# A change to a kernel

A Trainium2 kernel in Tile. Each change is traced through the code before it is run; then its result is given, and at the end why.

## The inputs

From the reference program:

~~~python
kernel_name = 'mk_metaformer_d1_conv_nchw256_43d981'
~~~

The reference program's inputs, by name, type and shape:

~~~text
x: float32 [4, 256, 64, 64]
L0_conv_w_off0: float32 [27, 256, 3, 3]
L0_conv_b_off0: float32 [27]
L0_conv_w0: float32 [256, 256, 3, 3]
L0_conv_b0: float32 [256]
L0_conv_w_off1: float32 [27, 256, 3, 3]
L0_conv_b_off1: float32 [27]
L0_conv_w1: float32 [256, 256, 3, 3]
L0_conv_b1: float32 [256]
L0_conv_w_off2: float32 [27, 256, 3, 3]
L0_conv_b_off2: float32 [27]
L0_conv_w2: float32 [256, 256, 3, 3]
L0_conv_b2: float32 [256]
L0_ffn_gate_w: float32 [256, 8]
L0_ffn_gate_b: float32 [8]
L0_ffn_W1: float32 [8, 256, 512]
L0_ffn_b1: float32 [8, 512]
L0_ffn_W2: float32 [8, 512, 256]
L0_ffn_b2: float32 [8, 256]
~~~

## The kernel

This version passes the check below. Parts that the changes do not touch are left out, as marked.

~~~python
from contextlib import ExitStack, nullcontext
import concourse.bass as bass
import concourse.tile as tile
from concourse import mybir
from concourse.masks import make_identity
from concourse._compat import with_exitstack
F32 = mybir.dt.float32
I32 = mybir.dt.int32
BF16 = mybir.dt.bfloat16
F16 = mybir.dt.float16
AF = mybir.ActivationFunctionType
ALU = mybir.AluOpType
AX = mybir.AxisListType
P = 128
H = W = 64
C = 256
CC = C // P
K = 9
NL = 3
TPB = 4
BLK = P * TPB
NB = H * W // BLK
RPB = BLK // W
J = TPB * K
TR, TC = H + 2, W + 3
Q = 32
NQ = P // Q
E = 8
HID = 512
HC = HID // P
FT_LOG = 8
FT = 1 << FT_LOG
FU = FT // P
GB = 9
LAG = 2
NW = 3
LEAST = 2.0**-30
WINN = CC * (RPB + 2) * W
W1N = CC * HID + HC
W2N = HC * C + C
EPS_C = 1e-6
EPS_T = 1e-5
ROOT_BITS = float(0x5F3759DF)
@with_exitstack
def metaformer_kernel(ctx: ExitStack, tc: tile.TileContext, ins: dict, out: bass.AP):
    Weave(ctx, tc, ins, out).run()
def normalise(nc, pool, src, dst, eps, nm, scalar):
    T = src.shape[1]
    mv = pool.tile([P, T, nc.vector.BN_AGGR_DIM], F32, tag="mv", name=f"mv_{nm}")
    for t in range(T):
        st = pool.tile([P, nc.vector.BN_STATS_DIM], F32, tag="st", name=f"st_{nm}_{t}")
# ... lines 52 to 54 left out
    ve, rs, sq = (
        pool.tile([P, T], F32, tag=tag, name=f"{tag}_{nm}") for tag in ("ve", "rs", "sq")
# ... lines 57 to 61 left out
    for _ in range(3):
# ... lines 63 to 65 left out
    if scalar:
        away = pool.tile([P, T], F32, tag="away", name=f"away_{nm}")
# ... lines 68 to 80 left out
class Group:
    def __init__(self, b, n0, n1):
        self.b, self.n0, self.n1 = b, n0, n1
        self.nm = f"{b}_{n0}"
        self.M = (n1 - n0) * TPB
        self.NU = 2 * self.M + E - 1
        self.NP = (self.NU - E - 1) // FU
        self.NF = self.NP + E + 1
        self.starts = [(self.NF * i + NW - 1) // NW for i in range(NW + 1)]
        self.zt, self.acc, self.gy, self.sums, self.py = {}, [], [], [], None
        self.order = [self.starts[s % NW] + s // NW for s in range(self.NF)]
        assert sorted(self.order) == list(range(self.NF))
    def units(self, f):
        return (FU * f, FU) if f < self.NP else (f + self.NP, 1)
class Lane:
    def __init__(self):
        self.pieces, self.credit = [], 0.0
    def put(self, taps, fn):
        self.pieces.append((taps, fn))
    def pop(self):
        self.pieces.pop(0)[1]()
    def go(self, taps):
        self.credit = self.credit + taps if self.pieces else 0.0
        while self.pieces and self.pieces[0][0] <= self.credit:
            self.credit -= self.pieces[0][0]
            self.pop()
class Weave:
    def __init__(self, ctx, tc, ins, out):
        nc = self.nc = tc.nc
        self.tc = tc
        self.ins = ins
# ... lines 112 to 114 left out
        def pool(name, bufs, **kw):
            return ctx.enter_context(tc.tile_pool(name=name, bufs=bufs, **kw))
        self.cst = pool("cst", 1)
        self.dram = pool("dram", 1, space=bass.MemoryType.DRAM)
        self.wkp = pool("wkp", 1)
        self.plan = pool("plan", 9)
        self.win = pool("win", 2)
        self.wt = pool("wt", 3)
        self.small = pool("small", 1)
        self.big = pool("big", 2)
        self.ffn = pool("ffn", 2)
        self.rt = pool("rt", 1)
        self.rt2 = pool("rt2", 2)
# ... lines 128 to 130 left out
        self.gat = pool("gat", GB)
        self.ps = pool("ps", 3, space=bass.MemoryType.PSUM)
        self.ps1 = pool("ps1", 1, space=bass.MemoryType.PSUM)
        self.routes, self.tiles, self.sums = Lane(), Lane(), Lane()
        self.side, self.plans_side, self.pre_side = [], [], []
        self.last = self.gathered = self.turned = None
        self.starting, self.draining, self.later = True, False, []
        self.parts, self.pairs = [], []
    def constants(self):
        nc, cst, ins = self.nc, self.cst, self.ins
        self.ident = cst.tile([P, P], F32, name="ident")
        make_identity(nc, self.ident)
        self.strips = cst.tile([P, Q], F32, name="strips")
# ... lines 144 to 150 left out
        self.base = cst.tile([P, NB, TPB, K, 2], F32, name="base")
        nc.sync.dma_start(self.base.rearrange("p n t k d -> p (n t k d)"), ins["base"])
        self.wo, self.bo, self.bk = [], [], []
        for l in range(NL):
            queue = nc.sync if l == 0 else nc.gpsimd
            wo = cst.tile([P, K, CC, Q], F32, name=f"wo_{l}")
            queue.dma_start(wo, ins[f"conv_w_off{l}"].rearrange("k (c p) o -> p k c o", p=P))
            bo = cst.tile([P, 1], F32, name=f"bo_{l}")
            queue.dma_start(bo, ins[f"conv_b_off{l}"].rearrange("(o a) -> o a", a=1))
            bk = cst.tile([P, CC], F32, name=f"bk_{l}")
# ... lines 161 to 165 left out
    def room(self, tag, shape, name, gat=True):
        if not (self.starting and gat):
            return self.big.tile([P, *shape], F32, tag=tag, name=name)
        g = self.gat.tile([P, 2, 2, C], F32, tag="g", name=name)
        return g.rearrange("p x s f -> p (x s f)").rearrange("p (a b) -> p a b", a=shape[0])
    def tables_init(self):
        nc = self.nc
        zero = self.big.tile([P, 4 * C], F32, tag="a", name="zero")
        nc.vector.memset(zero, 0.0)
        self.tables = []
        for s in range(4):
            tb = self.dram.tile([TR * TC, 2 * C], F32, name=f"tab_{s}", tag=f"tab_{s}")
# ... lines 178 to 184 left out
    def ffn_constants(self):
        nc, cst, ins = self.nc, self.cst, self.ins
        self.t_dram = [
            [
                self.dram.tile([P, TPB, C], F32, name=f"t_{b}_{n}", tag=f"t_{b}_{n}")
                for n in range(NB)
            ]
            for b in range(self.B)
        ]
        nu = max(g.NU for g in self.groups)
        for g in self.groups:
            g.zd = self.dram.tile([g.M * P, C], F32, name=f"z_{g.nm}", tag=f"z_{g.nm}")
        self.ys = [
            self.dram.tile([nu * P, C], F32, name=f"ys_{i}", tag=f"ys_{i}") for i in range(3)
        ]
        self.gw = cst.tile([P, CC, E], F32, name="gw")
        nc.sync.dma_start(self.gw, ins["gate_w"].rearrange("(c p) e -> p c e", p=P))
        self.gb = cst.tile([P, E], F32, name="gb")
        nc.sync.dma_start(self.gb, ins["gate_b"])
        self.gsum = cst.tile([P, E], F32, name="gsum")
        self.before = cst.tile([P, E, E], BF16, name="before")
# ... lines 206 to 208 left out
        self.ones = cst.tile([P, P], F32, name="ones")
        nc.vector.memset(self.ones, 1.0)
        gp = self.ps.tile([P, E], F32, tag="tp", name="gp")
# ... lines 212 to 216 left out
        self.upper = cst.tile([P, P], F32, name="upper")
        nc.gpsimd.affine_select(
            self.upper, self.ones, pattern=[[1, P]], base=0, channel_multiplier=-1,
            compare_op=ALU.is_gt, fill=0.0,
        )
        self.fresh = {}
        for M in {g.M for g in self.groups}:
            fresh = cst.tile([P, E, M], F32, name=f"fresh_{M}")
            nc.vector.memset(fresh, 1.0)
            nc.vector.memset(fresh[:, :, 0:1], 0.0)
            self.fresh[M] = fresh
        part_i = cst.tile([P, 1], I32, name="part_i")
        nc.gpsimd.iota(part_i, pattern=[[0, 1]], base=0, channel_multiplier=1)
        self.part = cst.tile([P, 1], F32, name="part")
        nc.vector.tensor_copy(self.part, part_i)
        row_i = self.big.tile([P, P], I32, tag="hv", name="row_i")
        nc.gpsimd.iota(row_i, pattern=[[1, P]], base=0, channel_multiplier=0)
        self.row_f = cst.tile([P, P], F32, name="row_f")
        nc.vector.tensor_copy(self.row_f, row_i)
        assert nu <= P
        self.token = {}
        for M in {g.M for g in self.groups}:
            assert M * P // 2 <= 2048
            token = cst.tile([P, M], F32, name=f"token_{M}")
            nc.vector.tensor_scalar(
                token, self.row_f[:, :M], float(P), self.part, ALU.mult, ALU.add
            )
            nc.vector.tensor_scalar(token, token, float(M * P // 2), None, ALU.subtract)
            self.token[M] = token
        self.w = None
    def table(self, l, b):
        return self.tables[2 * (b % 2) + (NL * (b // 2) + l) % 2]
    def window(self, b, n, nm, spare):
        if spare:
            if n % 2 == 0:
                self.spare = self.wt.tile([P, 2, WINN], F32, tag="wt", name=f"win_{nm}")
            w = self.spare[:, n % 2, :].rearrange("p (c r w) -> p c r w", c=CC, w=W)
        else:
            w = self.win.tile([P, CC, RPB + 2, W], F32, tag=f"win{b % 2}", name=f"win_{nm}")
        if n == 0:
            self.nc.vector.memset(w[:, :, 0, :], 0.0)
        if n == NB - 1:
            self.nc.vector.memset(w[:, :, RPB + 1, :], 0.0)
        return w
# ... lines 261 to 275 left out
    def store_table(self, l, b, n, w):
        nc = self.nc
        nm = f"{l}_{b}_{n}"
        vv = w.rearrange("p c r w -> p c (r w)")
        for t0 in range(0, TPB, 2):
            yield
            hv = self.big.tile([P, 2, C], F32, tag="hv", name=f"hv_{nm}_{t0}")
            tp = self.ps.tile([P, 2, C], F32, tag="tp", name=f"tpv_{nm}_{t0}")
# ... lines 284 to 290 left out
            self.enter(l, b, RPB * n + 2 * t0, hv)
    def enter(self, l, b, row, hv):
        v = self.table(l, b).rearrange("(r c) f -> r c f", c=TC)
        last = 2 * hv.shape[1] - 1
        for d in range(2):
            for s in range(2):
                r0 = row + d + 1 - s
                self.nc.sync.dma_start(
                    v[r0 : r0 + last : 2, 1 : W + 1, s * C : (s + 1) * C].rearrange(
                        "t x f -> x t f"
                    ),
                    hv[d * W : (d + 1) * W, :, :],
                )
    def off_block(self, l, b, n, w):
        nc = self.nc
        nm = f"{l}_{b}_{n}"
        po = self.ps1.tile([P, BLK], F32, tag="po", name=f"po_{nm}")
# ... lines 308 to 316 left out
        for m, (ky, kx, c, r0, r1) in enumerate(terms):
# ... lines 318 to 327 left out
        om = self.small.tile([P, BLK], F32, tag="om", name=f"om_{nm}")
        nc.scalar.activation(om, po, AF.Identity, bias=self.bo[l])
        yield
        pm = self.ps.tile([P, TPB, 3 * K], F32, tag="tp", name=f"pm_{nm}")
# ... lines 332 to 339 left out
        def small(tag, shape=(P, J, 2), dt=F32):
            return self.small.tile(list(shape), dt, tag=tag, name=f"{tag}_{nm}")
        idx = self.plan.tile([P, J], I32, tag=f"idx{b % 2}", name=f"idx_{nm}")
        cf = self.plan.tile([P, J, 3], F32, tag=f"cf{b % 2}", name=f"cf_{nm}")
# ... lines 344 to 362 left out
        up = small("pi")
# ... lines 364 to 374 left out
        first = small("pf")
        nc.vector.tensor_scalar(first, nfr, 1.0, LEAST, ALU.add, ALU.max)
        inv = small("pi")
# ... lines 378 to 382 left out
    def pre_block(self, b, n, wins, spare, spill=0):
        nc = self.nc
        nm = f"pre_{b}_{n}"
# ... lines 386 to 390 left out
        for t0 in range(0, TPB, 2):
            tp = self.ps.tile([P, 2, C], F32, tag="tp", name=f"tp_{nm}_{t0}")
# ... lines 393 to 410 left out
        for t0 in range(0, TPB, 2):
            tp = self.ps.tile([P, CC, 2 * P], F32, tag="tp", name=f"tp2_{nm}_{t0}")
# ... lines 413 to 424 left out
    def load_tap(self, l, k, i):
        wk = self.wkp.tile([P, CC, C], F32, tag=f"wk_{k}", name=f"wk_{i}_{k}")
        (self.nc.sync if i else self.nc.gpsimd).dma_start(
            wk, self.ins[f"conv_w{l}"][k].rearrange("(c p) o -> p c o", p=P)
        )
        self.wk[k] = wk
    def main_block(self, i, n, wins):
        l, b = self.stages[i][:2]
        plan = self.plans.pop((l, b, n))
        for k in range(K):
            for t0 in range(0, TPB, 2):
                ss = self.samples(i, n, k, t0, plan)
                self.pairs.append((i, n, k, t0, wins, ss))
                if len(self.pairs) > LAG:
                    self.turn()
            self.step(k, self.stages[i][3] - self.stages[i][2] == 1)
            self.pump()
    def samples(self, i, n, k, t0, plan):
# ... lines 443 to 445 left out
        for t in (t0, t0 + 1):
            j = t * K + k
            g = self.gat.tile([P, 2, 2, C], F32, tag="g", name=f"g_{i}_{n}_{j}")
# ... lines 449 to 458 left out
            s = self.smp.tile([P, C], F32, tag="s", name=f"s_{i}_{n}_{j}")
# ... lines 460 to 465 left out
    def turn(self):
        nc = self.nc
        i, n, k, t0, wins, ss = self.pairs.pop(0)
        nm = f"{i}_{n}_{k}"
        if t0 == 0:
            self.sT = self.smT.tile([P, CC, BLK], F32, tag="sT", name=f"sT_{nm}")
        tp = self.ps.tile([P, CC, 2 * P], F32, tag="tp", name=f"tp_{nm}_{t0}")
# ... lines 473 to 482 left out
    def share(self):
        nc = self.nc
        i, n, k, o, sT, wins = self.parts.pop(0)
        if k == 0 and o == 0:
            self.acc = self.ps1.tile([P, CC, BLK], F32, tag="acc", name=f"acc_{i}_{n}")
# ... lines 488 to 498 left out
    def finish(self, i, n, k, wins):
        nc = self.nc
        l, b, _, n1 = self.stages[i]
        nm = f"{i}_{n}"
# ... lines 503 to 512 left out
        else:
            r = self.big.tile([P, CC, BLK], F32, tag="a", name=f"r_{nm}")
# ... lines 515 to 522 left out
    def tokens(self, b, n, r):
        nc = self.nc
        nm = f"tok_{b}_{n}"
        grp = next(g for g in self.groups if g.b == b and g.n0 <= n < g.n1)
        if n == grp.n0:
            grp.cw = self.rt2.tile([P, 2, grp.M], F32, tag="cw", bufs=3, name=f"cw_{grp.nm}")
            grp.rk = self.rt2.tile([P, E, grp.M], F32, tag="rk", name=f"rk_{grp.nm}")
        xc = self.big.tile([P, CC, BLK], F32, tag="a", name=f"xr_{nm}")
        nc.sync.dma_start(xc, self.x[b, :, :, n * BLK : (n + 1) * BLK])
        yield
        with self.after(self.last):
            nc.vector.tensor_tensor(r, r, xc, ALU.add)
        yield
        tok = self.big.tile([P, TPB, C], F32, tag="b", name=f"t_{nm}")
        z = self.big.tile([P, TPB, C], F32, tag="b", name=f"z_{nm}")
        lg = self.small.tile([P, TPB, E], F32, tag="lg", name=f"lg_{nm}")
        for t0 in range(0, TPB, 2):
            tp = self.ps.tile([P, 2, C], F32, tag="tp", name=f"tp_{nm}_{t0}")
# ... lines 541 to 548 left out
        lp = self.ps.tile([P, TPB, E], F32, tag="tp", name=f"lp_{nm}")
# ... lines 550 to 561 left out
        rest = normalise(nc, self.small, tok, z, EPS_T, nm, False)
        with self.after(self.last):
            mean = next(rest)
            rs = next(rest)
        yield
        with self.after(self.last):
            next(rest, None)
        r0 = (n - grp.n0) * BLK
        nc.sync.dma_start(
            grp.zd[r0 : r0 + BLK, :].rearrange("(t p) c -> p t c", p=P), z
        )
        def small(tag, shape, dt=F32):
            return self.small.tile(list(shape), dt, tag=tag, name=f"{tag}_{nm}")
        yield
        shift = small("pr", (P, TPB, E))
        every = [P, TPB, E]
        nc.vector.tensor_tensor(
            shift,
# ... lines 580 to 597 left out
        pr = small("pr", (P, TPB, E))
        nc.vector.tensor_tensor(pr, lg, sm.unsqueeze(2).to_broadcast([P, TPB, E]), ALU.mult)
        mine = pr.unsqueeze(3).to_broadcast([P, TPB, E, E])
# ... lines 601 to 609 left out
        m0 = (n - grp.n0) * TPB
        rk = grp.rk[:, :, m0 : m0 + TPB].rearrange("p e m -> p m e")
        nc.vector.tensor_reduce(rk, gt, AX.X, ALU.add)
        for i in range(2):
            w = small("lg", (P, TPB, E))
            nc.vector.scalar_tensor_tensor(w, rk, float(i), pr, ALU.is_equal, ALU.mult)
            nc.vector.tensor_reduce(grp.cw[:, i, m0 : m0 + TPB], w, AX.X, ALU.add)
        if n == grp.n1 - 1:
            self.enqueue(grp)
    def route(self, grp):
        nc, M, NF = self.nc, grp.M, grp.NF
        grp.slots = self.rt2.tile([P, 2, M], I32, tag="slots", bufs=3, name=f"slots_{grp.nm}")
        grp.tok = self.rt2.tile([P, grp.NU], I32, tag="tok", name=f"tok_{grp.nm}")
        grp.wrow = self.rt2.tile([P, NF], I32, tag="wrow", name=f"wrow_{grp.nm}")
        def small(tag, shape, dt=F32):
            return self.rt.tile(list(shape), dt, tag=tag, name=f"{tag}_{grp.nm}")
        both = small("r0", (P, E, M))
        nc.vector.tensor_scalar(both, grp.rk, 1.0, None, ALU.is_le)
        rp = self.ps.tile([P, 2, E, M], F32, tag="tp", name=f"rp_{grp.nm}")
        nc.tensor.matmul(rp[:, 0], lhsT=self.upper, rhs=both, start=True, stop=True)
        nc.tensor.matmul(rp[:, 1], lhsT=self.ones, rhs=both, start=True, stop=True)
        tot = small("r1", (P, E, M))
        nc.vector.tensor_copy(tot, rp[:, 1])
        slot = small("r2", (P, E, M))
        nc.vector.tensor_tensor_scan(
            slot.rearrange("p e m -> p (e m)"),
            self.fresh[M].rearrange("p e m -> p (e m)"),
            tot.rearrange("p e m -> p (e m)"),
            0.0, ALU.mult, ALU.add,
        )
        ni = small("ni", (P, E), I32)
        nc.vector.tensor_scalar(ni, slot[:, :, M - 1], float(P - 1), None, ALU.add)
        two = small("two", (P, 2, E), I32)
        nc.vector.tensor_scalar(two[:, 0], ni, FT_LOG, None, ALU.logical_shift_right)
        nc.vector.tensor_scalar(
            two[:, 1], ni, FT_LOG - 1, 1, ALU.logical_shift_right, ALU.bitwise_and
        )
        nt = small("nt", (P, 2, E))
        nc.vector.tensor_copy(nt, two)
        end = small("end", (P, 2, E))
# ... lines 650 to 654 left out
        nc.vector.tensor_scalar(
            base, end[:, 0, E - 1 : E], float(FU), float(FU * grp.NP), ALU.mult, ALU.max
        )
        off = small("off", (P, 2, E))
        nc.vector.tensor_tensor(off, end, nt, ALU.subtract)
        nc.vector.tensor_scalar(off[:, 0], off[:, 0], float(FT), None, ALU.mult)
        nc.vector.tensor_scalar(off[:, 1], off[:, 1], base, float(P), ALU.add, ALU.mult)
        cut = small("cut", (P, E))
        nc.vector.tensor_scalar(cut, nt[:, 0], float(FT), None, ALU.mult)
        nc.vector.tensor_tensor(off[:, 1], off[:, 1], cut, ALU.subtract)
        nc.vector.tensor_tensor(off[:, 1], off[:, 1], off[:, 0], ALU.subtract)
        nc.vector.tensor_scalar(end[:, 0], end[:, 0], float(FU), None, ALU.mult)
        nc.vector.tensor_scalar(end[:, 1], end[:, 1], base, None, ALU.add)
        nc.vector.tensor_tensor(slot, slot, tot, ALU.subtract)
        nc.vector.tensor_tensor(slot, slot, rp[:, 0], ALU.add)
        every = [P, E, M]
        over = small("r1", (P, E, M))
        nc.vector.tensor_tensor(over, slot, cut.unsqueeze(2).to_broadcast(every), ALU.is_ge)
        nc.vector.tensor_tensor(
            over, over, off[:, 1].unsqueeze(2).to_broadcast(every), ALU.mult
        )
        nc.vector.tensor_tensor(slot, slot, over, ALU.add)
        nc.vector.tensor_tensor(
            slot, slot, off[:, 0].unsqueeze(2).to_broadcast(every), ALU.add
        )
        for i in range(2):
            mine = small("r0", (P, E, M))
            nc.vector.scalar_tensor_tensor(
                mine, grp.rk, float(i), slot, ALU.is_equal, ALU.mult
            )
            sf = small("sf", (P, M))
            nc.vector.tensor_reduce(sf, mine.rearrange("p e m -> p m e"), AX.X, ALU.add)
            nc.vector.tensor_copy(grp.slots[:, i, :], sf)
        first = small("first", (P, NF))
        nc.vector.tensor_scalar(first, self.row_f[:, :NF], float(grp.NP), None, ALU.add)
        nc.vector.scalar_tensor_tensor(
            first, self.row_f[:, :NF], float(FU), first, ALU.mult, ALU.min
        )
        ex = small("ex", (P, NF))
        part = small("exv", (P, NF))
        for v in range(2):
            past = small("r1", (P, NF, E))
            nc.vector.tensor_tensor(
                past,
                first.unsqueeze(2).to_broadcast([P, NF, E]),
                end[:, v].unsqueeze(1).to_broadcast([P, NF, E]),
                ALU.is_ge,
            )
            nc.vector.tensor_reduce(part if v else ex, past, AX.X, ALU.add)
        nc.vector.scalar_tensor_tensor(ex, ex, float(E), ex, ALU.is_lt, ALU.mult)
        nc.vector.tensor_tensor(ex, ex, part, ALU.add)
        nc.vector.tensor_scalar(ex, ex, float(E - 1), None, ALU.min)
        rows = small("rows", (P, NF))
        nc.vector.tensor_scalar(rows, ex, float(P), self.part, ALU.mult, ALU.add)
        same = small("same", (P, NF))
        nc.vector.tensor_tensor(same[:, 1:], ex[:, 1:], ex[:, : NF - 1], ALU.is_equal)
        for s in grp.starts[:NW]:
            nc.vector.memset(same[:, s : s + 1], 0.0)
        nc.vector.scalar_tensor_tensor(rows, same, float(E * P), rows, ALU.mult, ALU.add)
        nc.vector.tensor_copy(grp.wrow, rows)
        grp.digits = []
        for v, (op, k) in enumerate(((ALU.bitwise_and, P - 1), (ALU.logical_shift_right, 7))):
            di = small("di", (P, 2, M), I32)
            nc.vector.tensor_scalar(di, grp.slots, k, None, op)
            df = small(f"df{v}", (P, 2, M))
            nc.vector.tensor_copy(df, di)
            grp.digits.append(df)
        grp.inv = self.ps1.tile([P, grp.NU], F32, tag="py", name=f"inv_{grp.nm}")
    def invert(self, grp, m):
        nc = self.nc
        lo, hi = grp.digits
        n = grp.NU
        for i in range(2):
            nm = f"{grp.nm}_{m}_{i}"
            at = self.ffn.tile([P, P], F16, tag="at", name=f"at_{nm}")
            nc.vector.tensor_scalar(at, self.row_f, lo[:, i, m : m + 1], None, ALU.is_equal)
            num = self.ffn.tile([P, n], F16, tag="num", name=f"num_{nm}")
            nc.vector.tensor_scalar(
                num, self.row_f[:, :n], hi[:, i, m : m + 1], self.token[grp.M][:, m : m + 1],
                ALU.is_equal, ALU.mult,
            )
            nc.tensor.matmul(
                grp.inv, lhsT=at, rhs=num,
                start=(m == 0 and i == 0), stop=(m == grp.M - 1 and i == 1),
            )
        if m == grp.M - 1:
            nc.vector.tensor_scalar(
                grp.tok, grp.inv, float(grp.M * P // 2), None, ALU.add
            )
    def fetch(self, grp, step):
        if self.w is None:
            self.w = [
                self.wt.tile([P, 2, WINN], F32, tag="wt", name=f"w_{i}").rearrange(
                    "p a b -> p (a b)"
                )
                for i in range(NW)
            ]
        f = grp.order[step]
        self.nc.gpsimd.indirect_dma_start(
            out=self.w[step % NW][:, : W1N + W2N],
            out_offset=None,
            in_=self.ins["W"],
            in_offset=bass.IndirectOffsetOnAxis(ap=grp.wrow[:, f : f + 1], axis=0),
            bounds_check=E * P - 1,
            oob_is_err=False,
        )
        grp.zt[step] = []
        q, fu = grp.units(f)
        for u in range(fu):
            zt = self.ffn.tile([P, C], F32, tag=f"zt{u}", name=f"zt_{grp.nm}_{f}_{u}")
            j = q + u
            self.nc.gpsimd.indirect_dma_start(
                out=zt,
                out_offset=None,
                in_=grp.zd,
                in_offset=bass.IndirectOffsetOnAxis(ap=grp.tok[:, j : j + 1], axis=0),
            )
            grp.zt[step].append(zt)
    def fetch_next(self, grp, step):
        if step + 1 < grp.NF:
            with self.after(self.gathered):
                self.fetch(grp, step + 1)
    def expert(self, grp, step):
        nc = self.nc
        if step == 0:
            self.fetch(grp, 0)
            yield
        self.products(grp)
        f = grp.order[step]
        nm = f"{grp.nm}_{f}"
        w = self.w[step % NW]
        w1, w2 = w[:, :W1N], w[:, W1N : W1N + W2N]
        zt = grp.zt.pop(step)
        fu = len(zt)
        n = fu * P
        tp = self.ps.tile([P, CC, FT], F32, tag="tp", name=f"ftp_{nm}")
        for u in range(fu):
            for c in range(CC):
                nc.tensor.transpose(
                    tp[:, c, u * P : (u + 1) * P], zt[u][:, c * P : (c + 1) * P], self.ident
                )
        zT = self.ffn.tile([P, CC, FT], F32, tag="zT", bufs=1, name=f"fzT_{nm}")
        nc.scalar.copy(zT[:, :, :n], tp[:, :, :n])
        yield
        self.fetch_next(grp, step)
        hT = []
        for h0 in range(0, HC, 2):
            ph = self.ps1.tile([P, 2, FT], F32, tag="ph", name=f"ph_{nm}_{h0}")
            for h in range(2):
                for c in range(CC):
                    o = c * HID + (h0 + h) * P
                    nc.tensor.matmul(
                        ph[:, h, :n],
                        lhsT=w1[:, o : o + P],
                        rhs=zT[:, c, :n],
                        start=(c == 0),
                        stop=(c == CC - 1),
                    )
            ht = self.ffn.tile([P, 2, FT], F32, tag="hT", bufs=2, name=f"hT_{nm}_{h0}")
            for h in range(2):
                k = CC * HID + h0 + h
                nc.scalar.activation(
                    ht[:, h, :n], ph[:, h, :n], AF.Gelu, bias=w1[:, k : k + 1]
                )
            hT.append(ht)
        yield
        py = self.ps1.tile([P, FU, C], F32, tag="py", name=f"py_{nm}")
        for u in range(fu):
            for h in range(HC):
                nc.tensor.matmul(
                    py[:, u, :],
                    lhsT=hT[h // 2][:, h % 2, u * P : (u + 1) * P],
                    rhs=w2[:, h * C : (h + 1) * C],
                    start=(h == 0),
                    stop=(h == HC - 1),
                )
        grp.py = (f, py, w2)
    def products(self, grp):
# ... lines 833 to 835 left out
        f, py, w2 = grp.py
        grp.py = None
        q, fu = grp.units(f)
        y = self.ffn.tile([P, FU, C], F32, tag="y", bufs=1, name=f"y_{grp.nm}_{f}")
        with self.after(self.last):
            nc.vector.tensor_tensor(
                y[:, :fu],
                py[:, :fu],
                w2[:, HC * C :].unsqueeze(1).to_broadcast([P, fu, C]),
                ALU.add,
            )
        nc.sync.dma_start(
            self.ys[grp.i % 3][q * P : (q + fu) * P, :].rearrange("(u p) c -> p u c", u=fu),
            y[:, :fu],
        )
    def combine_load(self, grp, n, t0):
        a = self.ffn.tile([P, 2, C], F32, tag="c", bufs=3, name=f"ta_{grp.nm}_{n}_{t0}")
        self.nc.sync.dma_start(a, self.t_dram[grp.b][grp.n0 + n][:, t0 : t0 + 2, :])
        grp.acc.append(a)
    def combine_fetch(self, grp, m):
        if grp.last and m % 2 == 0:
            self.free = self.gat.tile([P, 2, 2, C], F32, tag="g", name=f"gy_{grp.nm}_{m}")
        for i in range(2):
            if grp.last:
                g = self.free[:, m % 2, i, :]
            else:
                g = self.gyp.tile([P, C], F32, tag="gy", name=f"gy_{grp.nm}_{m}_{i}")
# ... lines 863 to 873 left out
        nm = f"{grp.nm}_{m}"
# ... lines 875 to 885 left out
    def give(self, grp):
        nc = self.nc
        m, acc = grp.sums.pop(0)
        nm = f"{grp.nm}_{m}"
        tp = self.ps.tile([P, CC, 2 * P], F32, tag="tp", name=f"otp_{nm}")
# ... lines 891 to 898 left out
        o = self.ffn.tile([P, CC, 2 * P], F32, tag="o", bufs=1, name=f"o_{nm}")
        nc.scalar.copy(o, tp)
        p0 = grp.n0 * BLK + m * P
        nc.sync.dma_start(self.out_v[grp.b, :, :, p0 : p0 + 2 * P], o)
    def enqueue(self, grp):
        put = self.routes.put
        put(0, lambda: self.route(grp))
        for m in range(grp.M):
            put(0.5 if m else 3, lambda m=m: self.invert(grp, m))
        put(3, lambda: self.begin(grp))
    def begin(self, grp):
        for step in range(grp.NF):
            gen = self.expert(grp, step)
            pace = grp.pace * grp.units(grp.order[step])[1] / FU
            for _ in range(3 + (step == 0)):
                self.tiles.put(pace / 3, lambda gen=gen: next(gen, None))
        self.tiles.put(grp.pace / 3, lambda: self.products(grp))
        self.tiles.put(3, lambda: self.end(grp))
    def end(self, grp):
        put = self.sums.put
        put(0, lambda: self.combine_load(grp, 0, 0))
# ... lines 920 to 922 left out
        for m in range(grp.M):
            if m % 2 == 0 and m + 2 < grp.M:
                put(0, lambda m=m: self.combine_load(grp, *divmod(m + 2, TPB)))
            if m + ahead < grp.M:
                put(1, lambda m=m: self.combine_fetch(grp, m + ahead))
            put(1, lambda m=m: self.combine(grp, m))
        put(2, lambda: self.give(grp))
    def pump(self):
        for lane in (self.routes, self.tiles, self.sums):
            lane.go(1)
    def aside(self, steps, gen, plan=False, pre=False):
        side = self.plans_side if plan else self.pre_side if pre else self.side
        side.extend([gen] * steps)
    def step(self, k, short):
        for side, taps in (
            (self.plans_side, K), (self.side, 4 if short else K), (self.pre_side, K)
        ):
            for _ in range(-(-len(side) // max(1, taps - k))):
                next(side.pop(0), None)
    def after(self, newest):
        return nullcontext() if newest is None else self.tc.issue_after(newest.ins)
    def settle(self):
        while self.side or self.plans_side or self.pre_side:
            for side in (self.side, self.plans_side, self.pre_side):
                if side:
                    next(side.pop(0), None)
            if self.tiles.pieces:
                self.drain(1)
        self.draining = False
    def drain(self, pieces):
        self.draining = True
        for _ in range(pieces):
            if self.tiles.pieces:
                self.tiles.pop()
        if self.tiles.pieces:
            self.routes.go(pieces / 3)
            self.sums.go(2 * pieces / 3)
        elif self.routes.pieces:
            self.routes.pop()
        elif self.sums.pieces:
            self.sums.pop()
    def run(self):
# ... lines 965 to 970 left out
        beside = {(2, 0): 2, (2, 1): 3}
        last = self.B - 1
        self.groups = [Group(b, 0, NB) for b in range(last)]
        self.groups += [Group(last, 0, NB // 2), Group(last, NB // 2, NB)]
        for i, (g, pace) in enumerate(zip(self.groups, (5.0, 6.0, 2.0, 1.5, 0.0))):
            g.i, g.pace, g.last = i, pace, i + 1 == len(self.groups)
        self.plans = {}
        wins = {}
        pre = [
            self.pre_block(0, n, wins, n // 2 % 2 == 0, spill=n // 4) for n in range(NB)
        ]
        for gen in pre[:3]:
# ... lines 983 to 985 left out
        for n, gen in enumerate(pre):
# ... lines 987 to 998 left out
        rows = {}
        for i, (l, b, n0, n1) in enumerate(self.stages):
# ... lines 1001 to 1020 left out
def kernel(**inputs):
# ... lines 1022 to 1036 left out
    rows = []
# ... lines 1038 to 1052 left out
    ins = {
        k: nc.dram_tensor(f"in_{k}", v.shape, mybir.dt.from_np(v.dtype), kind="ExternalInput").ap()
        for k, v in arrays.items()
    }
    out = nc.dram_tensor("out", arrays["x"].shape, F32, kind="ExternalOutput").ap()
# ... lines 1058 to 1062 left out
~~~

## The check

Each version is built for the chip and then run in the instruction-level simulator with its race detector on. The run must end, and the outputs must be finite and agree with the reference within bounds. A version can fail by a data race, a semaphore race, a deadlock, NaN or inf, wrong values, a read of memory that it has not written, or a refusal by the build. The simulator fills memory that was never written with NaN and refuses most reads of bytes that still belong to an earlier tile. Tile gives a tile its slot at its first write; tiles of one tag take their slots in the order in which the code first writes them, while other ready work may be reordered; a deadlock over slots is found when the kernel is built. The race detector takes semaphore waits and drains, with what follows from them, as order. Queue order serves between TensorE's matmuls and transposes, except in the row-tile case below; on another engine it does not order a compute instruction's write after an earlier compute instruction's read, whatever the distance. It also counts as data races, when nothing orders them, two engines on one PSUM bank and 32-partition quadrant, reads included; two matmuls from different row tiles of one tiling mode into one bank and quadrant; and two Pool instructions in which different Q7 cores both read or both write the same 16 partitions, the cores being counted from each operand's start partition. A wait on an engine's compute instruction covers its earlier compute instructions. Most reads of SBUF or PSUM bytes last written under another tensor's name are refused, padding included.

## Change 1, to the kernel above

~~~diff
--- before.py
+++ after.py
@@ -34,6 +34,7 @@
 GB = 9
 LAG = 2
 NW = 3
+REG = H * W
 LEAST = 2.0**-30
 WINN = CC * (RPB + 2) * W
 W1N = CC * HID + HC
@@ -88,6 +89,7 @@
         self.NF = self.NP + E + 1
         self.starts = [(self.NF * i + NW - 1) // NW for i in range(NW + 1)]
         self.zt, self.acc, self.gy, self.sums, self.py = {}, [], [], [], None
+        self.placed = []
         self.order = [self.starts[s % NW] + s // NW for s in range(self.NF)]
         assert sorted(self.order) == list(range(self.NF))
     def units(self, f):
@@ -132,7 +134,7 @@
         self.ps = pool("ps", 3, space=bass.MemoryType.PSUM)
         self.ps1 = pool("ps1", 1, space=bass.MemoryType.PSUM)
         self.routes, self.tiles, self.sums = Lane(), Lane(), Lane()
-        self.side, self.plans_side, self.pre_side = [], [], []
+        self.side, self.plans_side, self.pre_side, self.place_side = [], [], [], []
         self.last = self.gathered = self.turned = None
         self.starting, self.draining, self.later = True, False, []
         self.parts, self.pairs = [], []
@@ -194,6 +196,13 @@
         nu = max(g.NU for g in self.groups)
         for g in self.groups:
             g.zd = self.dram.tile([g.M * P, C], F32, name=f"z_{g.nm}", tag=f"z_{g.nm}")
+        nought = self.big.tile([P, E * REG // P], F32, tag="a", name="nought")
+        nc.vector.memset(nought, 0.0)
+        self.ids = [
+            self.dram.tile([E * REG, 1], F32, name=f"ids_{i}", tag=f"ids_{i}") for i in range(2)
+        ]
+        for ids in self.ids:
+            nc.gpsimd.dma_start(ids.rearrange("(p a) b -> p (a b)", p=P), nought)
         self.ys = [
             self.dram.tile([nu * P, C], F32, name=f"ys_{i}", tag=f"ys_{i}") for i in range(3)
         ]
@@ -219,12 +228,9 @@
             self.upper, self.ones, pattern=[[1, P]], base=0, channel_multiplier=-1,
             compare_op=ALU.is_gt, fill=0.0,
         )
-        self.fresh = {}
-        for M in {g.M for g in self.groups}:
-            fresh = cst.tile([P, E, M], F32, name=f"fresh_{M}")
-            nc.vector.memset(fresh, 1.0)
-            nc.vector.memset(fresh[:, :, 0:1], 0.0)
-            self.fresh[M] = fresh
+        self.fresh = cst.tile([P, E, TPB], F32, name="fresh")
+        nc.vector.memset(self.fresh, 1.0)
+        nc.vector.memset(self.fresh[:, :, 0:1], 0.0)
         part_i = cst.tile([P, 1], I32, name="part_i")
         nc.gpsimd.iota(part_i, pattern=[[0, 1]], base=0, channel_multiplier=1)
         self.part = cst.tile([P, 1], F32, name="part")
@@ -234,15 +240,12 @@
         self.row_f = cst.tile([P, P], F32, name="row_f")
         nc.vector.tensor_copy(self.row_f, row_i)
         assert nu <= P
-        self.token = {}
-        for M in {g.M for g in self.groups}:
-            assert M * P // 2 <= 2048
-            token = cst.tile([P, M], F32, name=f"token_{M}")
-            nc.vector.tensor_scalar(
-                token, self.row_f[:, :M], float(P), self.part, ALU.mult, ALU.add
-            )
-            nc.vector.tensor_scalar(token, token, float(M * P // 2), None, ALU.subtract)
-            self.token[M] = token
+        self.start = cst.tile([P, E], F32, name="start")
+        nc.vector.tensor_scalar(self.start, self.row_f[:, :E], float(REG), None, ALU.mult)
+        self.token = cst.tile([P, NB * TPB], F32, name="token")
+        nc.vector.tensor_scalar(
+            self.token, self.row_f[:, : NB * TPB], float(P), self.part, ALU.mult, ALU.add
+        )
         self.w = None
     def table(self, l, b):
         return self.tables[2 * (b % 2) + (NL * (b // 2) + l) % 2]
@@ -527,6 +530,9 @@
         if n == grp.n0:
             grp.cw = self.rt2.tile([P, 2, grp.M], F32, tag="cw", bufs=3, name=f"cw_{grp.nm}")
             grp.rk = self.rt2.tile([P, E, grp.M], F32, tag="rk", name=f"rk_{grp.nm}")
+            grp.slot = self.rt2.tile([P, E, grp.M], F32, tag="slot", name=f"slot_{grp.nm}")
+            grp.full = self.rt2.tile([P, E], F32, tag="full", name=f"full_{grp.nm}")
+            nc.vector.tensor_copy(grp.full, self.start)
         xc = self.big.tile([P, CC, BLK], F32, tag="a", name=f"xr_{nm}")
         nc.sync.dma_start(xc, self.x[b, :, :, n * BLK : (n + 1) * BLK])
         yield
@@ -614,6 +620,63 @@
             w = small("lg", (P, TPB, E))
             nc.vector.scalar_tensor_tensor(w, rk, float(i), pr, ALU.is_equal, ALU.mult)
             nc.vector.tensor_reduce(grp.cw[:, i, m0 : m0 + TPB], w, AX.X, ALU.add)
+        self.aside(6, self.place(grp, n), place=True)
+    def place(self, grp, n):
+        nc = self.nc
+        nm = f"{grp.nm}_{n}"
+        m0 = (n - grp.n0) * TPB
+        rk, slot = grp.rk[:, :, m0 : m0 + TPB], grp.slot[:, :, m0 : m0 + TPB]
+        def small(tag, shape, dt=F32):
+            return self.small.tile(list(shape), dt, tag=tag, name=f"{tag}_{nm}")
+        both = small("lg", (P, E, TPB))
+        with self.after(self.last):
+            nc.vector.tensor_scalar(both, rk, 1.0, None, ALU.is_le)
+        yield
+        rp = self.ps.tile([P, 2, E, TPB], F32, tag="tp", name=f"rp_{nm}")
+        with self.after(self.turned):
+            nc.tensor.matmul(rp[:, 0], lhsT=self.upper, rhs=both, start=True, stop=True)
+            nc.tensor.matmul(rp[:, 1], lhsT=self.ones, rhs=both, start=True, stop=True)
+        up = small("rp", (P, 2, E, TPB))
+        nc.scalar.copy(up, rp)
+        yield
+        cs = small("pr", (P, E, TPB))
+        with self.after(self.last):
+            nc.vector.tensor_tensor_scan(
+                cs.rearrange("p e m -> p (e m)"),
+                self.fresh.rearrange("p e m -> p (e m)"),
+                up[:, 1].rearrange("p e m -> p (e m)"),
+                0.0, ALU.mult, ALU.add,
+            )
+        nc.vector.tensor_tensor(slot, cs, up[:, 1], ALU.subtract)
+        nc.vector.tensor_tensor(slot, slot, up[:, 0], ALU.add)
+        nc.vector.tensor_tensor(
+            slot, slot, grp.full.unsqueeze(2).to_broadcast([P, E, TPB]), ALU.add
+        )
+        nc.vector.tensor_tensor(grp.full, grp.full, cs[:, :, TPB - 1], ALU.add)
+        sf = small("sf", (P, 2, TPB))
+        for i in range(2):
+            mine = small("lg", (P, E, TPB))
+            nc.vector.scalar_tensor_tensor(mine, rk, float(i), slot, ALU.is_equal, ALU.mult)
+            nc.vector.tensor_reduce(
+                sf[:, i, :], mine.rearrange("p e m -> p m e"), AX.X, ALU.add
+            )
+        put = self.rt2.tile([P, 2, TPB], I32, tag="put", name=f"put_{nm}")
+        nc.vector.tensor_copy(put, sf)
+        ids, key = self.ids[grp.i % 2], f"place_{grp.nm}"
+        for t in range(TPB):
+            if t % 2 == 0:
+                yield
+            for i in range(2):
+                with self.after(self.gathered):
+                    ins = nc.gpsimd.indirect_dma_start(
+                        out=ids,
+                        out_offset=bass.IndirectOffsetOnAxis(ap=put[:, i, t : t + 1], axis=0),
+                        in_=self.token[:, m0 + t : m0 + t + 1],
+                        in_offset=None,
+                    ).ins
+                self.tc.declare_no_dep(ins, group=key, reason="rows of their own")
+                self.tc.add_to_no_dep_group(key, ins)
+                grp.placed.append(ins)
         if n == grp.n1 - 1:
             self.enqueue(grp)
     def route(self, grp):
@@ -623,22 +686,11 @@
         grp.wrow = self.rt2.tile([P, NF], I32, tag="wrow", name=f"wrow_{grp.nm}")
         def small(tag, shape, dt=F32):
             return self.rt.tile(list(shape), dt, tag=tag, name=f"{tag}_{grp.nm}")
-        both = small("r0", (P, E, M))
-        nc.vector.tensor_scalar(both, grp.rk, 1.0, None, ALU.is_le)
-        rp = self.ps.tile([P, 2, E, M], F32, tag="tp", name=f"rp_{grp.nm}")
-        nc.tensor.matmul(rp[:, 0], lhsT=self.upper, rhs=both, start=True, stop=True)
-        nc.tensor.matmul(rp[:, 1], lhsT=self.ones, rhs=both, start=True, stop=True)
-        tot = small("r1", (P, E, M))
-        nc.vector.tensor_copy(tot, rp[:, 1])
-        slot = small("r2", (P, E, M))
-        nc.vector.tensor_tensor_scan(
-            slot.rearrange("p e m -> p (e m)"),
-            self.fresh[M].rearrange("p e m -> p (e m)"),
-            tot.rearrange("p e m -> p (e m)"),
-            0.0, ALU.mult, ALU.add,
-        )
         ni = small("ni", (P, E), I32)
-        nc.vector.tensor_scalar(ni, slot[:, :, M - 1], float(P - 1), None, ALU.add)
+        with self.after(self.last):
+            nc.vector.scalar_tensor_tensor(
+                ni, grp.full, float(P - 1), self.start, ALU.add, ALU.subtract
+            )
         two = small("two", (P, 2, E), I32)
         nc.vector.tensor_scalar(two[:, 0], ni, FT_LOG, None, ALU.logical_shift_right)
         nc.vector.tensor_scalar(
@@ -659,23 +711,36 @@
         nc.vector.tensor_tensor(off, end, nt, ALU.subtract)
         nc.vector.tensor_scalar(off[:, 0], off[:, 0], float(FT), None, ALU.mult)
         nc.vector.tensor_scalar(off[:, 1], off[:, 1], base, float(P), ALU.add, ALU.mult)
-        cut = small("cut", (P, E))
-        nc.vector.tensor_scalar(cut, nt[:, 0], float(FT), None, ALU.mult)
-        nc.vector.tensor_tensor(off[:, 1], off[:, 1], cut, ALU.subtract)
-        nc.vector.tensor_tensor(off[:, 1], off[:, 1], off[:, 0], ALU.subtract)
         nc.vector.tensor_scalar(end[:, 0], end[:, 0], float(FU), None, ALU.mult)
         nc.vector.tensor_scalar(end[:, 1], end[:, 1], base, None, ALU.add)
-        nc.vector.tensor_tensor(slot, slot, tot, ALU.subtract)
-        nc.vector.tensor_tensor(slot, slot, rp[:, 0], ALU.add)
+        cut = small("cut", (P, E))
+        nc.vector.scalar_tensor_tensor(
+            cut, nt[:, 0], float(FT), self.start, ALU.mult, ALU.add
+        )
+        lie = small("lie", (P, 2, E))
+        nc.vector.tensor_tensor(lie[:, 0], self.start, off[:, 0], ALU.subtract)
+        nc.vector.tensor_tensor(lie[:, 1], cut, off[:, 1], ALU.subtract)
+        rise = small("rise", (P, 2, E))
+        nc.vector.memset(rise, 0.0)
+        nc.vector.tensor_tensor(
+            rise[:, :, : E - 1], lie[:, :, 1:], lie[:, :, : E - 1], ALU.subtract
+        )
+        yield
+        slot = grp.slot
         every = [P, E, M]
         over = small("r1", (P, E, M))
-        nc.vector.tensor_tensor(over, slot, cut.unsqueeze(2).to_broadcast(every), ALU.is_ge)
+        with self.after(self.last):
+            nc.vector.tensor_tensor(
+                over, slot, cut.unsqueeze(2).to_broadcast(every), ALU.is_ge
+            )
+        apart = small("apart", (P, E))
+        nc.vector.tensor_tensor(apart, lie[:, 0], lie[:, 1], ALU.subtract)
         nc.vector.tensor_tensor(
-            over, over, off[:, 1].unsqueeze(2).to_broadcast(every), ALU.mult
+            over, over, apart.unsqueeze(2).to_broadcast(every), ALU.mult
         )
         nc.vector.tensor_tensor(slot, slot, over, ALU.add)
         nc.vector.tensor_tensor(
-            slot, slot, off[:, 0].unsqueeze(2).to_broadcast(every), ALU.add
+            slot, slot, lie[:, 0].unsqueeze(2).to_broadcast(every), ALU.subtract
         )
         for i in range(2):
             mine = small("r0", (P, E, M))
@@ -685,24 +750,26 @@
             sf = small("sf", (P, M))
             nc.vector.tensor_reduce(sf, mine.rearrange("p e m -> p m e"), AX.X, ALU.add)
             nc.vector.tensor_copy(grp.slots[:, i, :], sf)
+        yield
         first = small("first", (P, NF))
         nc.vector.tensor_scalar(first, self.row_f[:, :NF], float(grp.NP), None, ALU.add)
         nc.vector.scalar_tensor_tensor(
             first, self.row_f[:, :NF], float(FU), first, ALU.mult, ALU.min
         )
         ex = small("ex", (P, NF))
-        part = small("exv", (P, NF))
+        num = small("num", (P, NF))
         for v in range(2):
             past = small("r1", (P, NF, E))
-            nc.vector.tensor_tensor(
-                past,
-                first.unsqueeze(2).to_broadcast([P, NF, E]),
-                end[:, v].unsqueeze(1).to_broadcast([P, NF, E]),
-                ALU.is_ge,
-            )
-            nc.vector.tensor_reduce(part if v else ex, past, AX.X, ALU.add)
+            with self.after(self.last):
+                nc.vector.tensor_tensor(
+                    past,
+                    first.unsqueeze(2).to_broadcast([P, NF, E]),
+                    end[:, v].unsqueeze(1).to_broadcast([P, NF, E]),
+                    ALU.is_ge,
+                )
+            nc.vector.tensor_reduce(num if v else ex, past, AX.X, ALU.add)
         nc.vector.scalar_tensor_tensor(ex, ex, float(E), ex, ALU.is_lt, ALU.mult)
-        nc.vector.tensor_tensor(ex, ex, part, ALU.add)
+        nc.vector.tensor_tensor(ex, ex, num, ALU.add)
         nc.vector.tensor_scalar(ex, ex, float(E - 1), None, ALU.min)
         rows = small("rows", (P, NF))
         nc.vector.tensor_scalar(rows, ex, float(P), self.part, ALU.mult, ALU.add)
@@ -712,35 +779,47 @@
             nc.vector.memset(same[:, s : s + 1], 0.0)
         nc.vector.scalar_tensor_tensor(rows, same, float(E * P), rows, ALU.mult, ALU.add)
         nc.vector.tensor_copy(grp.wrow, rows)
-        grp.digits = []
-        for v, (op, k) in enumerate(((ALU.bitwise_and, P - 1), (ALU.logical_shift_right, 7))):
-            di = small("di", (P, 2, M), I32)
-            nc.vector.tensor_scalar(di, grp.slots, k, None, op)
-            df = small(f"df{v}", (P, 2, M))
-            nc.vector.tensor_copy(df, di)
-            grp.digits.append(df)
-        grp.inv = self.ps1.tile([P, grp.NU], F32, tag="py", name=f"inv_{grp.nm}")
-    def invert(self, grp, m):
-        nc = self.nc
-        lo, hi = grp.digits
-        n = grp.NU
-        for i in range(2):
-            nm = f"{grp.nm}_{m}_{i}"
-            at = self.ffn.tile([P, P], F16, tag="at", name=f"at_{nm}")
-            nc.vector.tensor_scalar(at, self.row_f, lo[:, i, m : m + 1], None, ALU.is_equal)
-            num = self.ffn.tile([P, n], F16, tag="num", name=f"num_{nm}")
+        at = small("at", (P, 2))
+        for v in range(2):
+            past = small("past", (P, E))
+            nc.vector.tensor_scalar(past, end[:, v], self.part, None, ALU.is_le)
+            if v == 0:
+                pair = small("pair", (P, 1))
+                nc.vector.tensor_scalar(pair, past[:, E - 1 :], -1.0, 1.0, ALU.mult, ALU.add)
+            nc.vector.tensor_tensor(past, past, rise[:, v], ALU.mult)
+            nc.vector.tensor_reduce(at[:, v : v + 1], past, AX.X, ALU.add)
             nc.vector.tensor_scalar(
-                num, self.row_f[:, :n], hi[:, i, m : m + 1], self.token[grp.M][:, m : m + 1],
-                ALU.is_equal, ALU.mult,
-            )
-            nc.tensor.matmul(
-                grp.inv, lhsT=at, rhs=num,
-                start=(m == 0 and i == 0), stop=(m == grp.M - 1 and i == 1),
-            )
-        if m == grp.M - 1:
-            nc.vector.tensor_scalar(
-                grp.tok, grp.inv, float(grp.M * P // 2), None, ALU.add
-            )
+                at[:, v : v + 1], at[:, v : v + 1], lie[:, v, 0:1], None, ALU.add
+            )
+        row = small("row", (P, 1))
+        nc.vector.tensor_tensor(row, at[:, 0:1], at[:, 1:2], ALU.subtract)
+        nc.vector.scalar_tensor_tensor(row, row, pair, at[:, 1:2], ALU.mult, ALU.add)
+        nc.vector.tensor_scalar(row, row, 1.0 / P, self.part, ALU.mult, ALU.add)
+        line = small("line", (P, 1), I32)
+        nc.vector.tensor_scalar(row, row, 0.0, float(E * REG // P - 1), ALU.max, ALU.min)
+        nc.vector.tensor_copy(line, row)
+        yield
+        lists = small("r0", (P, P))
+        with self.after(self.gathered):
+            ins = nc.gpsimd.indirect_dma_start(
+                out=lists[: grp.NU],
+                out_offset=None,
+                in_=self.ids[grp.i % 2].rearrange("(n a) b -> n (a b)", a=P),
+                in_offset=bass.IndirectOffsetOnAxis(ap=line[: grp.NU, 0:1], axis=0),
+            ).ins
+        for placed in grp.placed:
+            self.tc.add_manual_dep(
+                ins, placed.name,
+                mybir.DependencyInfo(mybir.DependencyClass.Sync, mybir.DependencyReason.DATA),
+                reason="the rows that are read",
+            )
+        grp.placed = []
+        yield
+        tp = self.ps.tile([P, grp.NU], F32, tag="tp", name=f"lists_{grp.nm}")
+        with self.after(self.turned):
+            nc.tensor.transpose(tp, lists[: grp.NU, :], self.ident[: grp.NU, : grp.NU])
+        with self.after(self.last):
+            nc.vector.tensor_scalar(grp.tok, tp, float(M * P - 1), None, ALU.min)
     def fetch(self, grp, step):
         if self.w is None:
             self.w = [
@@ -902,10 +981,10 @@
         nc.sync.dma_start(self.out_v[grp.b, :, :, p0 : p0 + 2 * P], o)
     def enqueue(self, grp):
         put = self.routes.put
-        put(0, lambda: self.route(grp))
-        for m in range(grp.M):
-            put(0.5 if m else 3, lambda m=m: self.invert(grp, m))
-        put(3, lambda: self.begin(grp))
+        gen = self.route(grp)
+        for taps in range(6):
+            put(min(1, taps), lambda: next(gen, None))
+        put(1, lambda: self.begin(grp))
     def begin(self, grp):
         for step in range(grp.NF):
             gen = self.expert(grp, step)
@@ -930,20 +1009,22 @@
     def pump(self):
         for lane in (self.routes, self.tiles, self.sums):
             lane.go(1)
-    def aside(self, steps, gen, plan=False, pre=False):
+    def aside(self, steps, gen, plan=False, pre=False, place=False):
         side = self.plans_side if plan else self.pre_side if pre else self.side
+        side = self.place_side if place else side
         side.extend([gen] * steps)
     def step(self, k, short):
         for side, taps in (
-            (self.plans_side, K), (self.side, 4 if short else K), (self.pre_side, K)
+            (self.plans_side, K), (self.side, 4 if short else K), (self.pre_side, K),
+            (self.place_side, K + k),
         ):
             for _ in range(-(-len(side) // max(1, taps - k))):
                 next(side.pop(0), None)
     def after(self, newest):
         return nullcontext() if newest is None else self.tc.issue_after(newest.ins)
     def settle(self):
-        while self.side or self.plans_side or self.pre_side:
-            for side in (self.side, self.plans_side, self.pre_side):
+        while self.side or self.plans_side or self.pre_side or self.place_side:
+            for side in (self.side, self.plans_side, self.pre_side, self.place_side):
                 if side:
                     next(side.pop(0), None)
             if self.tiles.pieces:
@@ -972,7 +1053,7 @@
         last = self.B - 1
         self.groups = [Group(b, 0, NB) for b in range(last)]
         self.groups += [Group(last, 0, NB // 2), Group(last, NB // 2, NB)]
-        for i, (g, pace) in enumerate(zip(self.groups, (5.0, 6.0, 2.0, 1.5, 0.0))):
+        for i, (g, pace) in enumerate(zip(self.groups, (6.0, 7.5, 2.4, 1.5, 0.0))):
             g.i, g.pace, g.last = i, pace, i + 1 == len(self.groups)
         self.plans = {}
         wins = {}
~~~

### Trace

1. The hunks, in order.
 - `REG = H * W` = 4096; `Group.placed`; a new list `place_side`.
 - ffn_constants: `nought` (pool big, tag "a"), two DRAM tiles `ids_0/1` of [32768, 1], zeroed from the gpsimd queue. `fresh` shrinks to [P, 8, 4]. `token` becomes one [P, 32] tile, and `start` [P, 8] is added.
 - tokens: `grp.slot` and `grp.full` in rt2; `enqueue` moves to the end of a new generator `place`.
 - `place`: pool small tags lg, rp, pr, sf; rt2 tag put; PSUM tag tp; eight scatters per block.
 - `route`: a generator working with absolute slots. New rt tags are lie, rise, apart, num, at, past, pair, row, line. A gather goes into tag r0, and a transpose into tag tp.
 - `invert` and its "py" PSUM tile go; `enqueue`, `aside`, `step`, `settle` and the paces follow.

2. Is every `ids` byte written before it is read? `ids.rearrange("(p a) b -> p (a b)", p=P)` gives [128, 256], and `nought` is [P, 8*4096/128] = [P, 256], set by memset. All 32768 words of both tiles become 0.0 under their own names. `nought` is 1 KiB in tag "a", whose `zero` tile is 4 KiB.

3. The positions in `place`. The rank columns are `m0 = (n - grp.n0) * TPB`: n=0 gives 0:4, n=4 gives 16:20, n=7 gives 28:32. `fresh` is 0 at m=0 of each expert and 1 elsewhere, so the scan restarts per expert and `cs` is an inclusive sum of column totals. `slot = cs - up[:,1] + up[:,0] + full` is the exclusive rank plus `full`, which starts at e*4096 by `nc.vector.tensor_copy(grp.full, self.start)`. Then `full` gains `cs[:, :, 3]`. An expert gets each token at most once, so its rank stays below 4096 and regions never meet. The largest index is 32767; fp32 and the int32 `put` hold it exactly.

4. PSUM of `rp`: 2*8*4 floats are 256 bytes, one bank. Both matmuls have start=True on disjoint columns. The Trainium skill's PSUM page says such a start clears bits and not data, and neither group accumulates afterwards, so the first result survives. `nc.scalar.copy(up, rp)` evacuates both halves, with its dependency on TensorE set by Tile.

5. The scatters: `in_=self.token[:, m0 + t : m0 + t + 1]` sends (m0+t)*128+p, which matches the zd row `r0 + t*128 + p`. Are the rows within one DMA unique? Each (partition, t, i) has its own expert rank, so yes. The duplicate-index hazard on the skill's DMA page therefore does not arise.

6. Are the scatters ordered against other accesses of `ids`? Within a group the no-dep declaration removes edges, but rows are disjoint. The key is `place_{grp.nm}`, so edges to the zeroing DMA and to an earlier group's gather lie outside it. The gather gets an explicit Sync edge to every entry of `grp.placed`, 64 for a full group and 32 for a half one. This matters because DMAs complete out of order. Group i+2 reuses `ids[i % 2]`. If only its first scatter kept the edge to the old gather, its siblings are later instructions on the gpsimd queue and could issue only after that wait, unless reordered. The old gather was issued several route steps after its own last block, a whole batch earlier (half of one for group 4). The argument of `add_manual_dep` fits the described order (from instruction, then the name of the other).

7. Can pool small deadlock, since "lg" and "pr" have one slot and tokens uses both? The cycle would need `both` of block n written between the next block's `lg` and `pr`, with `cs` before that `pr`. `aside(6, ...)` starts `place` when tokens(n) ends; its list is served after `side` in the same step. With `K + k`, taps - k = 9, so up to nine entries go one per tap. Trips: 1 `both`; 2 matmuls and copy; 3 `cs`, `mine`, `put`; 4 t=0,1; 5 t=2,3 and the end. Shared tags are finished on trip 3. tokens(n+1) spends two steps (load, add) before it can write `lg`. In `settle` one entry is popped from each list per round, so trip 3 falls in the round of the second tokens step, ahead of `lg`. In the main loop tokens(n+1) is queued by a later block's finish; the caller's lines are left out, but LAG=2 pairs puts it at or after tap 1 of the next block, when trip 3 falls at latest near tap 1. No inversion shows on the printed lines.

8. Space: fresh and token lose about 1.4 KiB; r2, di and df lose about 1.8 KiB; at and num lose about 0.8 KiB. slot adds 2 KiB, up 256 bytes, and the rest are tens of bytes each. Growth is not positive apart from padding of small tiles. PSUM loses a user of "py".

9. The algebra in `route`. ni = full + 127 - start = count + 127, as before. The new `lie0 = start - off0` and `lie1 = start + 256*nt0 - off1`. Below `cut`, slot - lie0 = rank + off0. Above it, slot + (lie0 - lie1) - lie0 = rank - 256*nt0 + off1. Both equal the removed expressions: there off1 had cut and off0 subtracted, then off0 was added.

10. The inverse list. For unit j (the partition), past sums `rise` over ends at or below j, so at[v] = lie[v, e(j)], with rise[E-1] = 0 clamping to expert 7. `pair` = 1 while j lies below the last pair end. `row / 128 + j` has lie a multiple of 128 (off0 of 256, off1 of 128, start of 4096), so it is a whole number; max/min clip to 0..255. Test: expert 0 with 300 tokens has ni=427, nt0=1, nt1=1. Unit 0 reads line 0 and unit 1 line 1. Its single unit at base reads (256 - 128*base)/128 + base = line 2, where ranks 256 to 299 lie. Closed by `cut` and `lie1`.

11. Padding and stale entries: unused words are zero or tokens of group i-2. Group 4, with M=16, can find values up to 4095 left by group 2. `nc.vector.tensor_scalar(grp.tok, tp, float(M * P - 1), None, ALU.min)` caps them at 2047, so the zd gather stays in bounds, and those rows are never addressed by `slots`.

12. The gather and transpose: for NU = 71, `lists[:71]` is written in full and only those partitions are read. The transpose is [71,128] into [128,71], with a 71x71 identity, 284 bytes of PSUM. Pointer scalars (`part`, `pair`, `lie[:, v, 0:1]`) are fp32 [P,1] in SBUF, all starting at partition 0.

13. Generator counts: `route` has four yields, so five `next` calls finish it, and `enqueue` gives six before `begin`. `grp.tok` and `wrow` exist before `fetch`. `place` has yields after `both`, after the copy, and at t=0 and t=2: five calls out of six. `enqueue` runs at its end, when all scatters are in `placed`. `settle` also empties `place_side`.

14. Lifetimes: `slot` and `full` have two buffers, as `rk` has, and their last readers sit in the first two route pieces. `put` has two buffers, released by its eight DMAs. Since route leaves the lane at about one piece per tap, group i is read out before group i+2 starts.

15. Weighing: no fault is met on the printed lines. The riskiest new access is the gather of `ids` after scatters with edges removed, closed by the `add_manual_dep` loop over `grp.placed`. Residual doubt lies in the interleaving of lg and pr, since the step counts for tokens are left out, and in how the no-dep group treats edges outside it. The forecast is that it passes.

Verdict before the run: it passes the check (chance of passing: 71 in 100).

### Result

The version passed the check. It also gave the right result on a Trainium2 chip.

## Why change 1 passed

A near version produced NaN or inf:

~~~text
NonfiniteError: zs_0_952 has 24832 nan elements, 37.890625% of the runs that the gather moves
~~~

From that version to this one (the hunks that bear on the fault; 8 others are left out):

~~~diff
--- before.py
+++ after.py
@@ -195,7 +195,13 @@
         ]
         nu = max(g.NU for g in self.groups)
-        self.zs = [
-            self.dram.tile([E * REG, C], F32, name=f"zs_{i}", tag=f"zs_{i}") for i in range(2)
+        for g in self.groups:
+            g.zd = self.dram.tile([g.M * P, C], F32, name=f"z_{g.nm}", tag=f"z_{g.nm}")
+        nought = self.big.tile([P, E * REG // P], F32, tag="a", name="nought")
+        nc.vector.memset(nought, 0.0)
+        self.ids = [
+            self.dram.tile([E * REG, 1], F32, name=f"ids_{i}", tag=f"ids_{i}") for i in range(2)
         ]
+        for ids in self.ids:
+            nc.gpsimd.dma_start(ids.rearrange("(p a) b -> p (a b)", p=P), nought)
         self.ys = [
             self.dram.tile([nu * P, C], F32, name=f"ys_{i}", tag=f"ys_{i}") for i in range(3)
@@ -563,4 +573,8 @@
         with self.after(self.last):
             next(rest, None)
+        r0 = (n - grp.n0) * BLK
+        nc.sync.dma_start(
+            grp.zd[r0 : r0 + BLK, :].rearrange("(t p) c -> p t c", p=P), z
+        )
         def small(tag, shape, dt=F32):
             return self.small.tile(list(shape), dt, tag=tag, name=f"{tag}_{nm}")
@@ -656,7 +670,7 @@
                 with self.after(self.gathered):
                     ins = nc.gpsimd.indirect_dma_start(
-                        out=zs,
+                        out=ids,
                         out_offset=bass.IndirectOffsetOnAxis(ap=put[:, i, t : t + 1], axis=0),
-                        in_=z[:, t, :],
+                        in_=self.token[:, m0 + t : m0 + t + 1],
                         in_offset=None,
                     ).ins
@@ -788,4 +780,45 @@
         nc.vector.scalar_tensor_tensor(rows, same, float(E * P), rows, ALU.mult, ALU.add)
         nc.vector.tensor_copy(grp.wrow, rows)
+        at = small("at", (P, 2))
+        for v in range(2):
+            past = small("past", (P, E))
+            nc.vector.tensor_scalar(past, end[:, v], self.part, None, ALU.is_le)
+            if v == 0:
+                pair = small("pair", (P, 1))
+                nc.vector.tensor_scalar(pair, past[:, E - 1 :], -1.0, 1.0, ALU.mult, ALU.add)
+            nc.vector.tensor_tensor(past, past, rise[:, v], ALU.mult)
+            nc.vector.tensor_reduce(at[:, v : v + 1], past, AX.X, ALU.add)
+            nc.vector.tensor_scalar(
+                at[:, v : v + 1], at[:, v : v + 1], lie[:, v, 0:1], None, ALU.add
+            )
+        row = small("row", (P, 1))
+        nc.vector.tensor_tensor(row, at[:, 0:1], at[:, 1:2], ALU.subtract)
+        nc.vector.scalar_tensor_tensor(row, row, pair, at[:, 1:2], ALU.mult, ALU.add)
+        nc.vector.tensor_scalar(row, row, 1.0 / P, self.part, ALU.mult, ALU.add)
+        line = small("line", (P, 1), I32)
+        nc.vector.tensor_scalar(row, row, 0.0, float(E * REG // P - 1), ALU.max, ALU.min)
+        nc.vector.tensor_copy(line, row)
+        yield
+        lists = small("r0", (P, P))
+        with self.after(self.gathered):
+            ins = nc.gpsimd.indirect_dma_start(
+                out=lists[: grp.NU],
+                out_offset=None,
+                in_=self.ids[grp.i % 2].rearrange("(n a) b -> n (a b)", a=P),
+                in_offset=bass.IndirectOffsetOnAxis(ap=line[: grp.NU, 0:1], axis=0),
+            ).ins
+        for placed in grp.placed:
+            self.tc.add_manual_dep(
+                ins, placed.name,
+                mybir.DependencyInfo(mybir.DependencyClass.Sync, mybir.DependencyReason.DATA),
+                reason="the rows that are read",
+            )
+        grp.placed = []
+        yield
+        tp = self.ps.tile([P, grp.NU], F32, tag="tp", name=f"lists_{grp.nm}")
+        with self.after(self.turned):
+            nc.tensor.transpose(tp, lists[: grp.NU, :], self.ident[: grp.NU, : grp.NU])
+        with self.after(self.last):
+            nc.vector.tensor_scalar(grp.tok, tp, float(M * P - 1), None, ALU.min)
     def fetch(self, grp, step):
         if self.w is None:
@@ -805,19 +838,16 @@
             oob_is_err=False,
         )
-        fu = grp.units(f)[1]
-        zt = self.ffn.tile([P, FU, C], F32, tag="zt", name=f"zt_{grp.nm}_{f}")
-        ins = self.nc.gpsimd.indirect_dma_start(
-            out=zt[:, :fu].rearrange("p u c -> p (u c)"),
-            out_offset=None,
-            in_=self.zs[grp.i % 2].rearrange("(n u) c -> n (u c)", u=fu),
-            in_offset=bass.IndirectOffsetOnAxis(ap=grp.zrow[:, f : f + 1], axis=0),
-        ).ins
-        for placed in grp.placed:
-            self.tc.add_manual_dep(
-                ins, placed.name,
-                mybir.DependencyInfo(mybir.DependencyClass.Sync, mybir.DependencyReason.DATA),
-            )
-        grp.placed = []
-        grp.zt[step] = [zt[:, u, :] for u in range(fu)]
+        grp.zt[step] = []
+        q, fu = grp.units(f)
+        for u in range(fu):
+            zt = self.ffn.tile([P, C], F32, tag=f"zt{u}", name=f"zt_{grp.nm}_{f}_{u}")
+            j = q + u
+            self.nc.gpsimd.indirect_dma_start(
+                out=zt,
+                out_offset=None,
+                in_=grp.zd,
+                in_offset=bass.IndirectOffsetOnAxis(ap=grp.tok[:, j : j + 1], axis=0),
+            )
+            grp.zt[step].append(zt)
     def fetch_next(self, grp, step):
         if step + 1 < grp.NF:
~~~

The place most easily broken is the padding: expert regions hold `E * REG` = 32768 words, but a full group scatters only 2 × 4096 = 8192, and the gather reads whole lines of 128 words.

`nc.gpsimd.dma_start(ids.rearrange("(p a) b -> p (a b)", p=P), nought)`, after `nc.vector.memset(nought, 0.0)`, writes every word of both `ids` tiles first. A padding word is then 0.0 or an older token. `float(M * P - 1), None, ALU.min` keeps it inside `grp.zd`, whose rows the stores of `z` all write. Padding results are never picked by `grp.slots`.

The near version scattered the z rows themselves into `self.zs`, which nothing filled, and gathered whole runs from it in `fetch`. Its message counts 24832 NaN elements, 37.890625%, so 65536 elements, which is 128 partitions × 2 units × 256. That is 97 rows of 256 that no token reached. The deciding rule, that never-written memory is NaN, is the check's, and the message shows it; both versions carry the `add_manual_dep` ordering, so that is not what differs. That the failing gather was a pair step of `fetch` is likely; the message names only `zs_0_952`.

The trace in hindsight. The forecast was right. Steps 2 and 11 decided it: zeros under the `ids` names, then the cap to `M * P - 1`. Step 15 names the scatter-to-gather order as riskiest; the near version has that ordering too, and failed on padding that step 2 had closed. One detail of step 11 is too narrow: groups 0, 2 and 4 share `ids_0`, so group 4 can also find tokens of group 0, which the same cap covers. Rechecked: 64 and 32 scatters, 71 units, five calls each for `place` and `route`, and line 2 in the 300-token test. Step 7 rested on the left-out callers of `tokens`, and step 6 on how a no-dep group treats outside edges; the pass settles both for this build and these inputs.

To carry over. When a scatter fills a buffer sparsely and a gather reads whole runs of it, check that some line writes the gaps first and that stale index values are capped to rows that exist.
